# A change to a kernel

A Trainium2 kernel in raw Bass for eight cores. Each change is traced through the code before it is run; then its result is given, and at the end why.

## The inputs

From the reference program:

~~~python
kernel_name = 'mk_flamingo_gated_d4_seqx_r8_32a6c6'
~~~

The reference program's inputs, by name, type and shape, before any split over the cores:

~~~text
x: float32 [16, 64, 512]
ctx_4096: float32 [16, 64, 512]
pos_BxS2: int32 [16, 64]
mask_BxSxS2_ik0: int32 [16, 64, 64]
g_xattn: float32 [4]
g_ffn: float32 [4]
L0_xattn_Wq: float32 [512, 4096]
L0_xattn_Wk: float32 [512, 512]
L0_xattn_Wv: float32 [512, 512]
L0_xattn_Wo: float32 [4096, 512]
L0_ffn_w_gate: float32 [256, 512]
L0_ffn_s_wgate: float32 [256]
L0_ffn_w_up: float32 [256, 512]
L0_ffn_s_wup: float32 [256]
L0_ffn_w_down: float32 [512, 256]
L0_ffn_s_wdown: float32 [512]
L0_ffn_inv_gate: float32 [512]
L0_ffn_inv_up: float32 [512]
L0_ffn_inv_inter: float32 [256]
L1_xattn_Wq: float32 [512, 4096]
L1_xattn_Wk: float32 [512, 1024]
L1_xattn_Wv: float32 [512, 1024]
L1_xattn_Wo: float32 [4096, 512]
L1_ffn_W_org: float32 [512, 512]
L1_ffn_lora_down: float32 [8, 512, 64]
L1_ffn_lora_up: float32 [8, 64, 512]
L1_ffn_lora_keys: float32 [8, 128]
L1_ffn_Wq: float32 [128, 512]
L2_xattn_Wq: float32 [1536, 512]
L2_xattn_Wk: float32 [384, 512]
L2_xattn_Wv: float32 [384, 512]
L2_xattn_Wo: float32 [512, 1536]
L2_ffn_W_base: float32 [512, 512]
L2_ffn_b_base: float32 [512]
L2_ffn_W_router: float32 [8, 512]
L2_ffn_A: float32 [8, 16, 512]
L2_ffn_B: float32 [8, 512, 16]
L3_ffn_w_gate_up: float32 [2752, 512]
L3_ffn_w_down: float32 [512, 1376]
~~~

## The kernel

This version passes the check below. Parts that the changes do not touch are left out, as marked.

~~~python
from contextlib import ExitStack
import numpy as np
import concourse.bass as bass
from concourse import mybir
CORES = 8
P = 128
B, S, D = 16, 64, 512
BC = B // CORES
KC = D // P
G = 4
BANK = 512
HIDDEN = 2.0 ** 64
FAR = -3.0e38
# ... lines 14 to 16 left out
GUESS_SCALE = ROOT_SCALE ** (1 / 3)
ROOT_GUESS = 519895977.0
I0, I3 = 256, 1376
# ... lines 20 to 25 stand in the diff
POSITIONS = 512
SUMMED_BY_DVE = (0,)
HD = (128, 128, 96)
# ... lines 29 to 35 left out
ALU, ACT, AX_X = mybir.AluOpType, mybir.ActivationFunctionType, mybir.AxisListType.X
# ... lines 37 to 43 left out
def signals(step):
    kind = step[0]
# ... lines 46 to 48 left out
        return dict(act=["hi"])
    if kind == "LO":
        return dict(dve=["lo"])
    if kind == "LN":
        root = ["half", "guess", "a", "y", "t", "q", "r"]
        return dict(dve=["z", "stats", "moments"] + root + CENTRED[step[1]] if step[1] in CENTRED else ["stats", "moments"] + root + ["z"])
    if kind == "TURN":
        return dict(pe=["turned"], act=["hi0", "hi1"], dve=["lo"])
    if kind == "SPREAD":
        return dict(act=["spread"])
    if kind == "GATES":
        return dict(act=["gates"])
    if kind == "ROPE":
        return dict(pe=["table"], dve=["table"])
    if kind == "HOT":
        return dict(dve=["pos", "neg", "wrap", "clip", "hot"])
    if kind == "MASK":
        return dict(dve=["magic", "one", "far"])
    if kind == "BLANK":
        return dict(pool=["blank"])
    if kind == "KEYS":
        return dict(pe=["made"]) if step[1] == 1 else dict(pe=["made"], act=["out"])
    if kind == "KROPE":
        return dict(dve=["cosed", "sined"], pool=["out"])
    if kind == "KTURN":
        return dict(pe=["turned"], act=["out"])
    if kind == "VALUES":
        return dict(pe=["made"], act=["out"])
    if kind == "QUERIES":
        return dict(pe=["made"]) if step[1] == 1 else dict(pe=["made"], act=["out"])
    if kind == "QROPE":
        return dict(dve=["cosed", "sined", "out"]) if step[1] in SUMMED_BY_DVE else dict(dve=["cosed", "sined"], pool=["out"])
    if kind == "QTURN":
        return dict(pe=["turned"], act=["out"]) if step[1] == 1 else dict(pe=["turned"], dve=["out"])
    if kind == "SCORES":
        return dict(pe=["made"], dve=["bias"], act=["exp"])
    if kind == "SCALE":
        return dict(dve=["inv"], pool=["p"])
    if kind == "PTURN":
        return dict(pe=["turned"], act=["out"])
    if kind == "PV":
        return dict(pe=["made"], act=["hi"], dve=["lo"])
    if kind == "WO":
        return dict(pe=["made"])
    if kind in ("OUT", "ADD1", "ADD3"):
        return dict(dve=["x"])
    if kind == "QUANT0":
        return dict(pool=["product1"], dve=["product0"] + [w + c for w in ("amax", "scale", "inverse", "q") for c in "01"])
    if kind == "QTURN0":
        return dict(pe=["turned"], act=["out"])
    if kind == "GATE0":
        return dict(pe=["made"], act=["tanh"], dve=["gate", "up", "silu", "gated", "clipped"])
    if kind == "QUANT0I":
        return dict(dve=["product", "amax", "scale", "inverse", "q"])
    if kind == "DOWN0":
        return dict(pe=["made"], dve=["scaled", "x"])
    if kind in ("LORA1", "BASE1", "BASE1LO", "UP1", "BASE2", "BASE2LO"):
        return dict(pe=["made"])
    if kind in ("MEAN1", "ROUTE1"):
        return dict(pe=["made"], dve=["out"])
    if kind == "SCORE1":
        return dict(pe=["made"], act=["exp"], dve=["max", "bias", "inv", "coef"])
    if kind == "COEF1":
        return dict(dve=["out"])
    if kind == "HTURN1":
        return dict(pe=["turned"], act=["hi"], dve=["lo"])
    if kind == "ROUTE2":
        return dict(pe=["made"], dve=["top", "where", "index", "gap", "den", "w1", "w2", "o1", "o2", "w", "hw"], act=["exp"])
    if kind == "BIAS2":
        return dict(pool=["gated", "x"])
    if kind == "HTURN2":
        return dict(pe=["turned"], act=["hi"], dve=["lo"])
# ... lines 121 to 139 stand in the diff
        return dict(pe=["turned"], act=["hi"], dve=["lo"])
    if kind == "DOWN3":
        return dict(pe=["made"])
    raise ValueError(kind)
def banks(step):
    kind = step[0]
    me = lambda bank, who, event: {bank: (who, step, event)}
# ... lines 147 to 153 left out
        bank = "q%d" % (step[2] % 2)
# ... lines 155 to 160 left out
        bank = "q%d" % (step[2] % 2)
# ... lines 162 to 188 left out
    if kind == "HTURN1":
        return me("v", "dve", "lo")
    if kind == "ROUTE2":
        return me("q0", "dve", "hw")
    if kind == "BASE2":
        return {"o": ("dve", ("ADD2",), "x")}
# ... lines 195 to 212 stand in the diff
        return me(("t", "p")[step[1] % 2], "dve", "lo")
    if kind == "DOWN3":
        return {"o": ("dve", ("ADD3",), "x")} if step[1] == 0 else {}
    return {}
def tiles_of(step):
    kind = step[0]
# ... lines 219 to 234 left out
    if kind in ("BASE1", "BASE1LO"):
# ... lines 236 to 240 left out
    if kind in ("BASE2", "BASE2LO"):
# ... lines 242 to 266 left out
FEED0 = """lo lo OUT:0 LN:f0 hi VALUES:1:1 lo hi hi KEYS:1:1 hi hi WARM:p:9:0 hi QUANT0 lo hi QTURN0:0 KROPE:0 lo
    QTURN0:1 lo GATE0 QUANT0I hi hi WARM:p:12:1 KROPE:1 KTURN:0 QTURN0:2 lo DOWN0 KTURN:1 LN:a1 TURN:a1 hi hi lo
# ... lines 269 to 277 stand in the diff
    kind, *rest = word.split(":")
    return (kind, *(int(r) if r.isdigit() else r if r == "ctx" or len(r) == 1 else (r[0], int(r[1])) for r in rest))
# ... lines 280 to 304 left out
    for step in main:
# ... lines 306 to 312 left out
    def split(queue, before=None):
# ... lines 314 to 323 left out
    for step in main:
# ... lines 325 to 336 left out
INPUTS = [("x", D, F32, 0), ("ident", P, F32, 0), ("ctx", D, F32, 1), ("gates", 16, F32, 1), ("pos", P, I32, 8),
          ("rope", POSITIONS // P * 2 * P, F32, 8), ("mask", BC * S, I32, 8), ("ffn0", 3 * D + 3 * I0, F32, 12),
          ("route1", KC * ROUTER + EXPERTS + P, F32, 26), ("bias2", D + 16, F32, 32), ("fourier", 14 * P, F32, 36)]
def build(nc, dram, y):
# ... lines 341 to 343 left out
    for step in steps:
# ... lines 345 to 349 left out
    for step in steps:
        for bank, reader in banks(step).items():
# ... lines 352 to 354 left out
    def at(who, step, event):
        return events[who, step, event]
    with ExitStack() as ctx:
        def sb(name, cols, dt=F32, stack=ctx):
            return stack.enter_context(nc.sbuf_tensor(name, [P, cols], dt))
        def sem(name):
            return ctx.enter_context(nc.semaphore(name))
        done = {e: sem(e + "_done") for e in ENGINES}
        pe_done, act_done, dve_done, pool_done = (done[e] for e in ENGINES)
        loaded = {name: sem("loaded_" + name) for name, *_ in INPUTS}
        tile_in = [sem("tile_in%d" % i) for i in range(RAW_SLOTS)]
        stored = sem("stored")
        x, ctxn, zn = sb("x_sb", D), sb("ctx_sb", D), sb("zn", D)
        zT, ctxT = sb("zT", 2 * KC * P, F32R), sb("ctxT", 2 * KC * P, F32R)
        hid = sb("hid", 2 * KC * BC * 2 * S, F32R)
        ident, gates, tg = sb("ident_sb", P), sb("gates_sb", 16), sb("tanh_gates", 8)
# ... lines 371 to 386 left out
        KT, V = sb("KT", 8 * P, F32, attn), sb("V", 8 * P, F32, attn)
        inner = ExitStack()
        QT = [sb("QT%d" % i, BC * G * S, F32, inner) for i in range(2)]
        prob = [sb("prob%d" % i, BC * (G // 2 * P + S), F32, inner) for i in range(2)]
        PT = sb("PT", G * P, F32, inner)
# ... lines 392 to 395 left out
        q0t, q0 = sb("q0t", 2 * D + I0, F32, ff0), sb("q0", 2 * D + I0, F32, ff0)
        qT0 = sb("qT0", 2 * D + I0, F32R, ff0)
        gu0, th0, in0, y0 = sb("gu0", 2 * I0, F32, ff0), sb("th0", I0, F32, ff0), sb("in0", I0, F32, ff0), sb("y0", D, F32, ff0)
        sc0 = sb("sc0", 16, F32, ff0)
        ff0.close()
        ff1 = ExitStack()
        mean1, same1 = sb("mean1", KC * P, F32, ff1), sb("same1", P, F32, ff1)
        q1, rt1 = sb("q1", P, F32, ff1), sb("rt1", 32, F32, ff1)
        h1, hT1 = sb("h1", D, F32, ff1), sb("hT1", 2 * D, F32R, ff1)
# ... lines 405 to 416 stand in the diff
        hT3 = sb("hT3", 2 * CHUNKS3 * P, F32R)
        bank = {n: ctx.enter_context(nc.psum_tensor("bank_" + n, [P, BANK], F32))
                for n in ("q0", "q1", "t", "s0", "s1", "p", "v", "o")}
        zTv, ctxTv = (t[:, :].rearrange("p (a k t) -> p a k t", a=2, k=KC) for t in (zT, ctxT))
        keys_of = hid[:, :].rearrange("p (a k b c) -> p a k b c", a=2, k=KC, b=BC)
        both_of = hid[:, :].rearrange("p (a k c) -> p a k c", a=2, k=KC)
        splitv = [w[:, :].rearrange("p (a c) -> p a c", a=2) for w in split]
        otv = [o[:, :].rearrange("p (a g b q) -> p a g b q", a=2, g=G, b=BC) for o in OT]
# ... lines 425 to 430 stand in the diff
                 "rope": rope[:, :], "mask": mraw[:, :], "ffn0": inv0[:, :], "route1": route1[:, :], "bias2": bias2[:, :],
                 "fourier": four[:, :]}
        def run(me, handlers):
# ... lines 434 to 438 left out
            def one(step, event):
                count[0] += 1
                assert events[me, step, event] == count[0], (me, step, event)
                return 1
# ... lines 443 to 445 left out
        def _(sp):
            waiting = list(INPUTS)
            offset = 0
            for i in range(len(tiles) + 1):
                while waiting and (waiting[0][3] <= i or i == len(tiles)):
# ... lines 451 to 453 left out
                    sp.dma_start(loads[name], dram[name]).then_inc(loaded[name], 16)
# ... lines 455 to 471 left out
        def _(pe):
            one = counter("pe")
            def bank_free(step, name):
                if bank_before[step, name] is not None:
                    pe.wait_ge(done[bank_before[step, name][0]], at(*bank_before[step, name]))
# ... lines 477 to 484 left out
            def three(out, lhs, rhs, first=True, last=True, lhs_hi=None, lhs_lo=None, rhs_lo=None, part=slice(3)):
# ... lines 486 to 488 left out
                for a, b, lo in passes[part]:
                    if lo is not None:
                        pe.wait_ge(dve_done, lo)
                    for i in range(len(lhs)):
                        if lhs_hi is not None and a == b == 0 and i == len(lhs) // 2:
                            pe.wait_ge(act_done, lhs_hi)
                        mm = pe.matmul(out, lhs[i][a], rhs[i][b], start=first and i == a == b == 0,
# ... lines 496 to 642 left out
            def quantized(out, c, w, w_lo, n, k0, width):
                for a in range(2):
                    if a == 1:
                        pe.wait_ge(dve_done, w_lo)
                    for k in range(n):
                        mm = pe.matmul(out, qT0[:, c * D + k * P:c * D + (k + 1) * P], w[:, a, k * D + k0:k * D + k0 + width],
                                       start=k == 0 and a == 0, stop=k == n - 1 and a == 1)
                return mm
            def gate0(step):
# ... lines 652 to 655 left out
                for c in range(2):
                    mm = quantized(bank["v"][:, c * I0:(c + 1) * I0], c, w, w_lo, KC, c * I0, I0)
# ... lines 658 to 680 left out
            def route2(step):
                from_latents(step, ("route2",), "q0", EXPERTS * RANK + EXPERTS)
            def mean1_(step):
# ... lines 684 to 686 left out
                for k in range(KC):
                    mm = pe.matmul(bank["s0"][:, k * P:(k + 1) * P], zn[:, k * P:(k + 1) * P], same1[:, :], start=True, stop=True)
                mm.then_inc(pe_done, one(step, "made"))
            def route1_(step):
                bank_free(step, "s1")
                pe.wait_ge(dve_done, at("dve", ("MEAN1",), "out"))
                for k in range(KC):
                    mm = pe.matmul(bank["s1"][:, 0:P], route1[:, k * ROUTER:(k + 1) * ROUTER], mean1[:, k * P:(k + 1) * P],
                                   start=k == 0, stop=k == KC - 1)
                mm.then_inc(pe_done, one(step, "made"))
# ... lines 697 to 701 left out
            def h_turn1(step):
                pe.wait_ge(dve_done, at("dve", ("COEF1",), "out"))
                bank_free(step, "v")
                for k in range(KC):
                    mm = pe.transpose(bank["v"][:, k * P:(k + 1) * P], h1[:, k * P:(k + 1) * P], ident[:, :])
                mm.then_inc(pe_done, one(step, "turned"))
            def up1(step):
                w = tile_split(("up1",))
                pe.wait_ge(act_done, at("act", ("HTURN1",), "hi"))
                three(bank["o"][:, :], [[hT1[:, a * D + k * P:a * D + (k + 1) * P] for a in range(2)] for k in range(KC)],
                      [[w[:, a, k * D:(k + 1) * D] for a in range(2)] for k in range(KC)], first=False,
                      lhs_lo=at("dve", ("HTURN1",), "lo")).then_inc(pe_done, one(step, "made"))
            def h_turn2(step):
                pe.wait_ge(dve_done, at("dve", ("ROUTE2",), "hw"))
                bank_free(step, "t")
                pe.transpose(bank["t"][:, 0:P], h2[:, :], ident[:, :]).then_inc(pe_done, one(step, "turned"))
            def add2(step):
                w = tile_split(("up2",))
                pe.wait_ge(act_done, at("act", ("HTURN2",), "hi"))
                three(bank["o"][:, :], [[hT2[:, a * P:(a + 1) * P] for a in range(2)]], [[w[:, a, 0:D] for a in range(2)]], first=False,
# ... lines 722 to 764 stand in the diff
                latents_in = transposed(("f", 3))
                w, w_lo = tile_hi(("gate3", m))
                o, n = GATE_BANKS[m % 3], 2 * gate_columns(m)
                bank_free(step, o)
                three(bank[o][:, 0:n], latents(), [[w[:, a, k * n:(k + 1) * n] for a in range(2)] for k in range(KC)], **latents_in, rhs_lo=w_lo
                      ).then_inc(pe_done, one(step, "made"))
            def h_turn3(step):
                m = step[1]
                pe.wait_ge(dve_done, at("dve", ("GATE3", m), "h"))
                o = ("t", "p")[m % 2]
                bank_free(step, o)
                for i in range(-(-gate_columns(m) // P)):
                    n = chunk_rows(2 * m + i)
                    mm = pe.transpose(bank[o][0:n, i * P:(i + 1) * P], h3[m % 2][:, i * P:i * P + n], ident[:, :])
                mm.then_inc(pe_done, one(step, "turned"))
            def down3(step):
                d = step[1]
                w = tile_split(("down3", d))
# ... lines 783 to 786 left out
                own = range(4 * d, min(4 * d + 4, CHUNKS3))
                hv = hT3[:, :].rearrange("p (a c t) -> p a c t", a=2, c=CHUNKS3)
                three(bank["o"][:, :], [[hv[0:chunk_rows(c), a, c, :] for a in range(2)] for c in own],
                      [[w[0:chunk_rows(c), a, (c % 4) * D:(c % 4 + 1) * D] for a in range(2)] for c in own],
                      d == 0, own[-1] == CHUNKS3 - 1,
                      lhs_lo=at("dve", last, "lo")).then_inc(pe_done, one(step, "made"))
# ... lines 793 to 800 stand in the diff
            def copy(dst, src, step, event, **scaled):
                act.activation(dst, src, ACT.Copy, **scaled).then_inc(act_done, one(step, event))
# ... lines 803 to 808 left out
            def turn(step):
                act.wait_ge(pe_done, at("pe", step, "turned"))
                for h in range(2):
                    own = slice(h * D // 2, (h + 1) * D // 2)
                    copy((ctxT if step[1] == "ctx" else zT)[:, own], bank["t"][:, own], step, "hi%d" % h)
            def spread(step):
                act.wait_ge(dve_done, at("dve", ("TURN", step[1]), "lo"))
# ... lines 816 to 821 left out
            def gate_tanh(step):
                act.wait_ge(loaded["gates"], 16)
# ... lines 824 to 847 left out
            def exp(step):
# ... lines 849 to 855 left out
                for t in range(G):
                    dst = own_keys(prob[g % 2])[:, t // (G // 2), t % (G // 2), :] if lay == 1 else prob[g % 2][:, t * P:(t + 1) * P]
                    c = (g % 2) * G + t
                    ins = act.activation(dst, bank["s%d" % (g % 2)][:, t * n:(t + 1) * n], ACT.Exp, bias=bias[:, c:c + 1], scale=-1.0,
# ... lines 860 to 894 left out
            def route1_exp(step):
                act.wait_ge(dve_done, at("dve", step, "bias"))
                act.activation(rt1[:, 8:16], bank["p"][:, 0:EXPERTS], ACT.Exp, bias=rt1[:, 1:2], scale=float(1.0 / np.sqrt(ROUTER)),
                               accum_out=rt1[:, 2:3]).then_inc(act_done, one(step, "exp"))
            def h_turn1(step):
                act.wait_ge(pe_done, at("pe", step, "turned"))
                copy(hT1[:, 0:D], bank["v"][:, :], step, "hi")
            def route2(step):
                act.wait_ge(dve_done, at("dve", step, "gap"))
                act.activation(rt2[:, 20:21], rt2[:, 19:20], ACT.Exp).then_inc(act_done, one(step, "exp"))
            def h_turn2(step):
# ... lines 906 to 926 stand in the diff
                act.wait_ge(pe_done, at("pe", step, "made"))
                if m:
                    act.wait_ge(dve_done, at("dve", ("GATE3", m - 1), "gated"))
                else:
                    act.wait_ge(dve_done, at("dve", ("LN", ("f", 3)), "tanh"))
                act.activation(th3[:, 0:n], bank[GATE_BANKS[m % 3]][:, 0:n], ACT.Tanh, scale=ln[:, 9:10]).then_inc(act_done, one(step, "tanh"))
            hv3 = hT3[:, :].rearrange("p (a c) -> p a c", a=2)
            def h_turn3(step):
                m = step[1]
                n, rows = -(-gate_columns(m) // P) * P, chunk_rows(2 * m)
                act.wait_ge(pe_done, at("pe", step, "turned"))
# ... lines 938 to 945 stand in the diff
            def then(step, event, ins):
                ins.then_inc(dve_done, one(step, event))
                dve.wait_ge(dve_done, at("dve", step, event))
            root, scaled_gate, half_root, half_square, row_sum = ln[:, 12:13], ln[:, 9:10], ln[:, 9:10], ln[:, 15:16], ln[:, 16:17]
            def gated_add(step, src, scalar):
                dve.scalar_tensor_tensor(x[:, :], src, scalar, x[:, :], ALU.mult, ALU.add, accum_out=row_sum).then_inc(dve_done, one(step, "x"))
            def split_lo(step):
                _, i, h = step
                dve.wait_ge(act_done, at("act", ("HI", i, h), "hi"))
                w = splitv[i % SPLIT_SLOTS]
# ... lines 956 to 962 stand in the diff
                    dve.wait_ge(loaded["x"], 16)
                else:
                    dve.wait_ge(dve_done, at("dve", X_FROM[tag], "x"))
                if tag in CENTRED:
                    dve.tensor_scalar(zn[:, :], x[:, :], float(D), row_sum, ALU.mult, ALU.subtract).then_inc(dve_done, one(step, "z"))
                then(step, "stats", dve.bn_stats(ln[:, 0:6], x[:, :]))
# ... lines 969 to 998 left out
            def rope_hot(step):
# ... lines 1000 to 1006 left out
                for c in range(POSITIONS // P):
                    ins = dve.tensor_scalar(hot[:, c * P:(c + 1) * P], pf, gates[:, 8 + c:9 + c], None, ALU.is_equal)
# ... lines 1009 to 1015 left out
                dve.tensor_copy(one_r[:, :], ident[:, :]).then_inc(dve_done, one(step, "one"))
# ... lines 1017 to 1107 left out
            def gate0(step):
                dve.wait_ge(pe_done, at("pe", step, "made"))
                for c, event in enumerate(("gate", "up")):
                    own = slice(c * I0, (c + 1) * I0)
# ... lines 1112 to 1129 left out
                dve.tensor_copy(mean1[:, :], bank["s0"][:, :]).then_inc(dve_done, one(step, "out"))
            def route1_(step):
                dve.wait_ge(pe_done, at("pe", step, "made"))
                dve.tensor_copy(q1[:, :], bank["s1"][:, 0:P]).then_inc(dve_done, one(step, "out"))
# ... lines 1134 to 1143 left out
                dve.tensor_tensor(per_expert(h1[:, :]), per_expert(bank["q0"][:, :]),
                                  rt1[:, 16:24].unsqueeze(2).broadcast_to([P, EXPERTS, RANK1]), ALU.mult).then_inc(dve_done, one(step, "out"))
            def h_turn1(step):
# ... lines 1147 to 1151 left out
            def route2(step):
                n, rt, b = EXPERTS * RANK, rt2, bank["q0"]
                dve.wait_ge(pe_done, at("pe", step, "made"))
                dve.wait_ge(loaded["bias2"], 16)
# ... lines 1156 to 1159 left out
                dve.wait_ge(act_done, at("act", step, "exp"))
# ... lines 1161 to 1163 left out
                for i in range(2):
                    dve.tensor_scalar(rt[:, 32 + 8 * i:40 + 8 * i], bias2[:, D:D + EXPERTS], rt[:, 16 + i:17 + i],
                                      rt[:, 22 + i:23 + i], ALU.is_equal, ALU.mult).then_inc(dve_done, one(step, "o%d" % (i + 1)))
                dve.wait_ge(dve_done, at("dve", step, "o2"))
                then(step, "w", dve.tensor_tensor(rt[:, 48:56], rt[:, 32:40], rt[:, 40:48], ALU.add))
                dve.scalar_tensor_tensor(h2[:, :].rearrange("p (e r) -> p e r", e=EXPERTS), b[:, 0:n].rearrange("p (e r) -> p e r", e=EXPERTS), 2.0,
                                         rt[:, 48:56].unsqueeze(2).broadcast_to([P, EXPERTS, RANK]), ALU.mult, ALU.mult).then_inc(dve_done, one(step, "hw"))
            def h_turn2(step):
                dve.wait_ge(act_done, at("act", step, "hi"))
                dve.tensor_tensor(hT2[:, P:2 * P], bank["t"][:, 0:P], f(hT2[:, 0:P]), ALU.subtract).then_inc(dve_done, one(step, "lo"))
            def add2(step):
                dve.wait_ge(pe_done, at("pe", step, "made"))
# ... lines 1176 to 1213 stand in the diff
                n, b = gate_columns(m), bank[GATE_BANKS[m % 3]]
                dve.wait_ge(act_done, at("act", step, "tanh"))
                if m >= 2:
                    dve.wait_ge(pe_done, at("pe", ("HTURN3", m - 2), "turned"))
                then(step, "gated", dve.scalar_tensor_tensor(t3[:, 0:n], th3[:, 0:n], 1.0, b[:, 0:n], ALU.add, ALU.mult))
                then(step, "h", dve.scalar_tensor_tensor(h3[m % 2][:, 0:n], t3[:, 0:n], half_square, b[:, n:2 * n], ALU.mult, ALU.mult))
            hv3 = hT3[:, :].rearrange("p (a c) -> p a c", a=2)
            def h_turn3(step):
# ... lines 1222 to 1224 left out
                own = slice(m * GATE3, m * GATE3 + n)
                dve.tensor_tensor(hv3[0:rows, 1, own], bank[("t", "p")[m % 2]][0:rows, 0:n], f(hv3[0:rows, 0, own]), ALU.subtract
                                  ).then_inc(dve_done, one(step, "lo"))
            def add3(step):
                dve.wait_ge(pe_done, at("pe", ("DOWN3", (CHUNKS3 - 1) // 4), "made"))
                gated_add(step, bank["o"][:, :], tg[:, 7:8])
# ... lines 1231 to 1237 stand in the diff
            one = counter("pool")
            def blank(step):
                pool.wait_ge(dve_done, at("dve", ("DOWN0",), "x"))
                for i in range(2):
                    ins = pool.memset(prob[i][:, :], 0.0)
                ins.then_inc(pool_done, one(step, "blank"))
            def rotated(step, dst, free):
# ... lines 1245 to 1247 left out
                pool.tensor_tensor(dst[:, :], turned[0][:, :], turned[1][:, :], ALU.add).then_inc(pool_done, one(step, "out"))
# ... lines 1249 to 1255 left out
            def scale_probs(step):
                _, lay, g = step
                pool.wait_ge(dve_done, at("dve", step, "inv"))
                pr = own_keys(prob[g % 2]) if lay == 1 else blocks(prob[g % 2][:, 0:G * P], P)
                inv = blocks(sinv[:, (g % 2) * G:(g % 2 + 1) * G], 1).broadcast_to(pr.shape)
                pool.tensor_tensor(pr, pr, inv, ALU.mult).then_inc(pool_done, one(step, "p"))
# ... lines 1262 to 1273 left out
def constants():
    inv = (1.0 / np.float32(10000.0) ** (np.arange(0, P, 2, dtype=np.float32) / np.float32(P))).astype(np.float32)
# ... lines 1276 to 1279 left out
    def fourier(n):
# ... lines 1281 to 1285 left out
        swap = np.concatenate([imag[:, fc], real[:, fs]], 1)
        swap[:, [0, h]] = 0.0
        wc = np.where((fc == 0) | (fc == h), 1.0, 2.0)[:, None] / n
        same = np.concatenate([wc * np.cos(a)[fc], (2.0 / n) * np.cos(a)[fs]], 0)
# ... lines 1290 to 1295 left out
    fwd, swap, same, cross = fourier(2 * S)
# ... lines 1297 to 1324 left out
        kind = name[0]
        if kind in ("q", "k", "v"):
# ... lines 1327 to 1371 left out
    for core in range(CORES):
        own = slice(core * BC, (core + 1) * BC)
        mask = a["mask_BxSxS2_ik0"][own].transpose(1, 0, 2).reshape(S, BC * S)
        cores.append(dict(every, x=a["x"][own].reshape(P, D), ctx=a["ctx_4096"][own].reshape(P, D),
                          pos=rows(a["pos_BxS2"][own].reshape(-1)), mask=np.concatenate([mask] * (P // S), 0)))
# ... lines 1377 to 1387 left out
~~~

## The check

Each version is built for the chip and then run in the instruction-level simulator with its race detector on. The run must end, and the outputs must be finite and agree with the reference within bounds. A version can fail by a data race, a semaphore race, a deadlock, NaN or inf, wrong values, a read of memory that it has not written, or a refusal by the build. The simulator fills memory that was never written with NaN and refuses most reads of bytes that still belong to an earlier tile.

## Change 1, to the kernel above

~~~diff
--- before.py
+++ after.py
@@ -20,6 +20,9 @@
 EXPERTS, RANK, RANK1, ROUTER = 8, 16, 64, 128
 GATE3 = 256
 GATE_BANKS = ("q0", "q1", "s0")
+SPECTRA3, LAGS_BANKS, TURNED3, MIX_BANKS = ("q0", "s0"), ("q1", "s1"), ("t", "q0"), (("p", "v"), ("s0", "q1"))
+MIX_COLS = D // 2
+N3 = MIX_COLS // S
 TILES3 = -(-I3 // GATE3)
 CHUNKS3 = -(-I3 // P)
 CENTRED = {("a", 1): ["table"], ("f", 1): ["gate", "same"], ("f", 2): ["gate"], ("f", 3): ["tanh", "gated"]}
@@ -121,19 +124,25 @@
     if kind == "ADD2":
         return dict(pe=["made"], dve=["x"])
     if kind == "CONTEXT3":
-        return dict(pe=["k", "kswap", "v0", "v1"], act=["v0", "v1"])
+        return dict(pe=["made"], act=["out"])
+    if kind == "VALUES3":
+        return dict(pe=["made"], act=["v0", "v1"])
     if kind == "FORWARD3":
-        return dict(pe=["q"], act=["q"], dve=["same", "swap"])
+        return dict(pe=["q"], dve=["products"])
     if kind == "INVERSE3":
-        return dict(pe=["corr"], act=["corr"])
+        return dict(pe=["corr"])
+    if kind == "TOP3":
+        return dict(dve=["top", "drop", "shift"], act=["terms", "exp"])
     if kind == "LAGS3":
-        return dict(dve=["top", "shift", "rest", "weights", "sum", "inv", "w"], act=["exp"])
+        return dict(dve=["rest", "sum", "inv", "weights", "w"])
     if kind == "WTURN3":
         return dict(pe=["turned"], act=["out"])
     if kind == "MIX3":
-        return dict(pe=["w0", "s0", "w1", "s1"], dve=["w0", "s0", "w1", "s1"])
+        return dict(pe=["made"], dve=["p0", "p1"])
     if kind == "RESULT3":
-        return dict(pe=["made"], dve=["x"])
+        return dict(pe=["made"])
+    if kind == "JOIN3":
+        return dict(dve=["x"])
     if kind == "GATE3":
         return dict(pe=["made"], act=["tanh"], dve=["gated", "h"])
     if kind == "HTURN3":
@@ -195,18 +204,19 @@
     if kind == "HTURN2":
         return me("t", "dve", "lo")
     if kind == "CONTEXT3":
-        return {"s0": ("dve", ("FORWARD3",), "same"), "s1": ("dve", ("FORWARD3",), "swap"),
-                "p": ("act", step, "v0"), "v": ("act", step, "v1")}
+        return me("s%d" % step[1], "act", "out")
+    if kind == "VALUES3":
+        return {"p": ("act", step, "v0"), "v": ("act", step, "v1")}
     if kind == "FORWARD3":
-        return me("q0", "act", "q")
+        return me(SPECTRA3[step[1]], "dve", "products")
     if kind == "INVERSE3":
-        return me("q1", "act", "corr")
+        return {LAGS_BANKS[step[1]]: ("dve", ("LAGS3", step[1]), "rest")}
     if kind == "WTURN3":
-        return me("t", "act", "out")
+        return me(TURNED3[step[1]], "act", "out")
     if kind == "MIX3":
-        return {"q0": ("dve", step, "w0"), "q1": ("dve", step, "s0"), "s0": ("dve", step, "w1"), "s1": ("dve", step, "s1")}
+        return {MIX_BANKS[step[1]][b]: ("dve", step, "p%d" % b) for b in range(BC)}
     if kind == "RESULT3":
-        return me("o", "dve", "x")
+        return {"o": ("dve", ("JOIN3",), "x")} if step[1] == 0 else {}
     if kind == "GATE3":
         return me(GATE_BANKS[step[1] % 3], "dve", "h")
     if kind == "HTURN3":
@@ -269,9 +279,9 @@
     lo"""
 FEED1 = """OUT:1 LN:f1 WARM:v:11:3 TURN:f1 hi lo MEAN1 lo LORA1 hi hi ROUTE1 SCORE1 COEF1 BASE1 HTURN1 lo BASE1LO hi hi
     lo UP1 WARM:v:15:4 ADD1 LN:a2 TURN:a2 lo lo lo hi"""
-FEED2 = """CONTEXT3 OUT:2 LN:f2 BIAS2 TURN:f2 ROUTE2 hi BASE2 HTURN2 hi lo BASE2LO ADD2 WARM:v:16:5"""
-MIX = """hi LN:a3 lo hi FORWARD3 lo WARM:v:4:6 hi hi INVERSE3 WARM:v:28:7 lo LAGS3 WTURN3 lo lo MIX3 lo lo RESULT3
-    WARM:v:7:8"""
+FEED2 = """OUT:2 LN:f2 BIAS2 CONTEXT3:0 TURN:f2 CONTEXT3:1 ROUTE2 hi BASE2 VALUES3 HTURN2 hi lo BASE2LO ADD2 WARM:v:16:5"""
+MIX = """hi LN:a3 lo hi FORWARD3:0 FORWARD3:1 lo INVERSE3:0 INVERSE3:1 hi hi TOP3:0 LAGS3:0 TOP3:1 WTURN3:0 MIX3:0 lo
+    LAGS3:1 WTURN3:1 RESULT3:0 MIX3:1 lo lo lo lo RESULT3:1 JOIN3 WARM:v:7:8"""
 FEED3 = """LN:f3 TURN:f3 GATE3:0 hi hi lo GATE3:1 hi hi lo lo GATE3:2 lo HTURN3:0 hi hi lo GATE3:3 hi hi lo lo HTURN3:1
     lo GATE3:4 HTURN3:2 hi GATE3:5 HTURN3:3 hi DOWN3:0 lo lo HTURN3:4 DOWN3:1 HTURN3:5 ADD3 DOWN3:2"""
 def step_of(word):
@@ -405,12 +415,13 @@
         ff1.close()
         attn.close()
         l3 = ExitStack()
-        va3 = [sb("va3_%d" % i, D, F32, l3) for i in range(2)]
+        va3, ka3 = sb("va3", 2 * D, F32, l3), sb("ka3", 2 * D, F32, l3)
         ff2 = ExitStack()
         h2, hT2, rt2, ix2 = sb("h2", P, F32, ff2), sb("hT2", 2 * P, F32R, ff2), sb("rt2", 64, F32, ff2), sb("ix2", 8, U32, ff2)
         ff2.close()
-        qa3, pr3, co3, ex3 = sb("qa3", D, F32, l3), sb("pr3", 6 * D, F32, l3), sb("co3", D, F32, l3), sb("ex3", D, F32, l3)
+        pr3, mix3, ex3 = sb("pr3", 2 * D, F32, l3), sb("mix3", 4 * D, F32, l3), sb("ex3", D, F32, l3)
         w3, wT3, top3, sm3 = sb("w3", D, F32, l3), sb("wT3", D, F32, l3), sb("top3", 64, F32, l3), sb("sm3", 16, F32, l3)
+        terms3 = sb("terms3", 64, F32, l3)
         l3.close()
         th3, t3 = sb("th3", GATE3), sb("t3", GATE3)
         h3 = [sb("h3_%d" % i, GATE3) for i in range(2)]
@@ -425,6 +436,10 @@
         f = lambda t: t.bitcast(F32)
         own_keys = lambda t: t[:, :].rearrange("p (b c) -> p b c", b=BC)[:, :, 0:G // 2 * P].rearrange("p b (j k) -> p b j k", j=G // 2)[:, :, :, 0:S]
         blocks = lambda t, n: t.rearrange("p (b j k) -> p b j k", b=BC, k=n)
+        spectra = lambda t, h: t[:, :].rearrange("p (i c) -> p i c", i=2)[:, :, h * MIX_COLS:(h + 1) * MIX_COLS]
+        pair = lambda t: t.rearrange("p (i c) -> p i c", i=2)
+        twice = lambda t: t.unsqueeze(1).broadcast_to([P, 2, MIX_COLS])
+        per_lag = lambda t, h: t[:, h * MIX_COLS:(h + 1) * MIX_COLS].rearrange("p (n t) -> p n t", t=S)
         heads = lambda t, lay: t[:, 0:G * HD[lay]].rearrange("p (g d) -> p g d", g=G)
         scale_of = lambda lay: float(1.0 / np.sqrt(HD[lay]))
         loads = {"ident": ident[:, :], "ctx": ctxn[:, :], "x": x[:, :], "gates": gates[:, :], "pos": pos[:, 0:P].bitcast(I32),
@@ -722,43 +737,61 @@
                       lhs_lo=at("dve", ("HTURN2",), "lo")).then_inc(pe_done, one(step, "made"))
             FO = lambda i: four[:, i * P:(i + 1) * P]
             def context3(step):
+                i = step[1]
                 pe.wait_ge(loaded["fourier"], 16)
-                for o, i, event in (("s0", 0, "k"), ("s1", 1, "kswap"), ("p", 4, "v0"), ("v", 5, "v1")):
+                bank_free(step, "s%d" % i)
+                pe.matmul(bank["s%d" % i][:, :], FO(i), ctxn[:, :], start=True, stop=True).then_inc(pe_done, one(step, "made"))
+            def values3(step):
+                pe.wait_ge(loaded["fourier"], 16)
+                for b, o in enumerate(("p", "v")):
                     bank_free(step, o)
-                    pe.matmul(bank[o][:, :], FO(i), ctxn[:, :], start=True, stop=True).then_inc(pe_done, one(step, event))
+                    own = slice(b * S, (b + 1) * S)
+                    mm = pe.matmul(bank[o][:, :], FO(4 + b)[own, :], ctxn[own, :], start=True, stop=True)
+                mm.then_inc(pe_done, one(step, "made"))
             def forward3(step):
+                h = step[1]
                 pe.wait_ge(dve_done, at("dve", ("LN", ("a", 3)), "z"))
-                bank_free(step, "q0")
-                pe.matmul(bank["q0"][:, :], FO(0), zn[:, :], start=True, stop=True).then_inc(pe_done, one(step, "q"))
+                bank_free(step, SPECTRA3[h])
+                pe.matmul(bank[SPECTRA3[h]][:, 0:MIX_COLS], FO(0), zn[:, h * MIX_COLS:(h + 1) * MIX_COLS], start=True, stop=True).then_inc(pe_done, one(step, "q"))
             def inverse3(step):
-                pe.wait_ge(dve_done, at("dve", ("FORWARD3",), "swap"))
-                bank_free(step, "q1")
-                for c in range(KC):
+                h = step[1]
+                pe.wait_ge(dve_done, at("dve", ("FORWARD3", h), "products"))
+                bank_free(step, LAGS_BANKS[h])
+                for c in range(MIX_COLS // P):
                     for i in range(2):
-                        mm = pe.matmul(bank["q1"][:, c * P:(c + 1) * P], pr3[:, (4 + i) * D + c * P:(4 + i) * D + (c + 1) * P], FO(2 + i),
-                                       start=i == 0, stop=i == 1)
+                        k = (2 * h + i) * MIX_COLS + c * P
+                        mm = pe.matmul(bank[LAGS_BANKS[h]][:, c * P:(c + 1) * P], pr3[:, k:k + P], FO(2 + i), start=i == 0, stop=i == 1)
                 mm.then_inc(pe_done, one(step, "corr"))
             def weights_turn3(step):
-                pe.wait_ge(dve_done, at("dve", ("LAGS3",), "w"))
-                bank_free(step, "t")
-                for c in range(KC):
-                    mm = pe.transpose(bank["t"][:, c * P:(c + 1) * P], w3[:, c * P:(c + 1) * P], ident[:, :])
+                h = step[1]
+                pe.wait_ge(dve_done, at("dve", ("LAGS3", h), "w"))
+                bank_free(step, TURNED3[h])
+                for c in range(MIX_COLS // P):
+                    own = slice(h * MIX_COLS + c * P, h * MIX_COLS + (c + 1) * P)
+                    mm = pe.transpose(bank[TURNED3[h]][:, c * P:(c + 1) * P], w3[:, own], ident[:, :])
                 mm.then_inc(pe_done, one(step, "turned"))
-            def mix3(step):
-                pe.wait_ge(act_done, at("act", ("WTURN3",), "out"))
-                for b in range(2):
-                    for i, name in enumerate("ws"):
-                        o = ("q0", "q1", "s0", "s1")[2 * b + i]
-                        bank_free(step, o)
-                        pe.matmul(bank[o][:, :], FO(6 + 2 * i + b), wT3[:, :], start=True, stop=True
-                                  ).then_inc(pe_done, one(step, "%s%d" % (name, b)))
+            def mix3_(step):
+                h = step[1]
+                pe.wait_ge(act_done, at("act", ("WTURN3", h), "out"))
+                for b in range(BC):
+                    bank_free(step, MIX_BANKS[h][b])
+                for i in range(2):
+                    for b in range(BC):
+                        own = slice(b * S, (b + 1) * S)
+                        mm = pe.matmul(bank[MIX_BANKS[h][b]][:, i * MIX_COLS:(i + 1) * MIX_COLS], FO(6 + 2 * i + b)[own, :],
+                                       wT3[own, h * MIX_COLS:(h + 1) * MIX_COLS], start=True, stop=True)
+                mm.then_inc(pe_done, one(step, "made"))
             def result3(step):
-                bank_free(step, "o")
-                for b in range(2):
-                    for i, name in enumerate("ws"):
-                        pe.wait_ge(dve_done, at("dve", ("MIX3",), "%s%d" % (name, b)))
-                        mm = pe.matmul(bank["o"][:, :], FO(10 + 2 * b + i), pr3[:, (2 * b + i) * D:(2 * b + i + 1) * D],
-                                       start=b + i == 0, stop=b + i == 2)
+                h = step[1]
+                if h == 0:
+                    bank_free(step, "o")
+                pe.wait_ge(dve_done, at("dve", ("MIX3", h), "p1"))
+                for i in range(2):
+                    for b in range(BC):
+                        own = slice(b * S, (b + 1) * S)
+                        k = ((2 * h + b) * 2 + i) * MIX_COLS
+                        mm = pe.matmul(bank["o"][own, h * MIX_COLS:(h + 1) * MIX_COLS], FO(10 + 2 * b + i)[:, own],
+                                       mix3[:, k:k + MIX_COLS], start=i == 0, stop=i == 1)
                 mm.then_inc(pe_done, one(step, "made"))
             def gate3(step):
                 m = step[1]
@@ -793,8 +826,8 @@
             run("pe", dict(WARM=warm, TURN=turn, ROPE=rope_tables, KEYS=keys, KTURN=keys_turn, VALUES=values, QUERIES=queries, QTURN=queries_turn,
                            SCORES=scores, PTURN=probs_turn, PV=probs_values, WO=output, QTURN0=quants_turn, GATE0=gate0, DOWN0=down0,
                            LORA1=lora1, MEAN1=mean1_, ROUTE1=route1_, SCORE1=score1, BASE1=base1, BASE1LO=base1_lo, HTURN1=h_turn1, UP1=up1, ROUTE2=route2, BASE2=base2, BASE2LO=base2_lo,
-                           HTURN2=h_turn2, ADD2=add2, CONTEXT3=context3, FORWARD3=forward3, INVERSE3=inverse3, WTURN3=weights_turn3,
-                           MIX3=mix3, RESULT3=result3, GATE3=gate3, HTURN3=h_turn3, DOWN3=down3))
+                           HTURN2=h_turn2, ADD2=add2, CONTEXT3=context3, VALUES3=values3, FORWARD3=forward3, INVERSE3=inverse3, WTURN3=weights_turn3,
+                           MIX3=mix3_, RESULT3=result3, GATE3=gate3, HTURN3=h_turn3, DOWN3=down3))
         @block.scalar
         def _(act):
             one = counter("act")
@@ -906,21 +939,25 @@
                 act.wait_ge(pe_done, at("pe", step, "turned"))
                 copy(hT2[:, 0:P], bank["t"][:, 0:P], step, "hi")
             def context3(step):
+                i = step[1]
+                act.wait_ge(pe_done, at("pe", step, "made"))
+                copy(ka3[:, i * D:(i + 1) * D], bank["s%d" % i][:, :], step, "out")
+            def values3(step):
+                act.wait_ge(pe_done, at("pe", step, "made"))
                 for b, o in enumerate(("p", "v")):
-                    act.wait_ge(pe_done, at("pe", step, "v%d" % b))
-                    copy(va3[b][:, :], bank[o][:, :], step, "v%d" % b)
-            def forward3(step):
-                act.wait_ge(pe_done, at("pe", step, "q"))
-                copy(qa3[:, :], bank["q0"][:, :], step, "q")
-            def inverse3(step):
-                act.wait_ge(pe_done, at("pe", step, "corr"))
-                copy(co3[:, :], bank["q1"][:, :], step, "corr")
-            def lags3(step):
+                    copy(va3[:, b * D:(b + 1) * D], bank[o][:, :], step, "v%d" % b)
+            def top3_(step):
+                h = step[1]
+                own = slice(h * 8 * N3, (h + 1) * 8 * N3)
+                act.wait_ge(dve_done, at("dve", step, "drop"))
+                act.activation(terms3[:, own], terms3[:, own], ACT.Exp).then_inc(act_done, one(step, "terms"))
                 act.wait_ge(dve_done, at("dve", step, "shift"))
-                act.activation(ex3[:, :], ex3[:, :], ACT.Exp).then_inc(act_done, one(step, "exp"))
+                act.activation(ex3[:, h * MIX_COLS:(h + 1) * MIX_COLS], ex3[:, h * MIX_COLS:(h + 1) * MIX_COLS], ACT.Exp
+                               ).then_inc(act_done, one(step, "exp"))
             def weights_turn3(step):
+                h = step[1]
                 act.wait_ge(pe_done, at("pe", step, "turned"))
-                copy(wT3[:, :], bank["t"][:, :], step, "out")
+                copy(wT3[:, h * MIX_COLS:(h + 1) * MIX_COLS], bank[TURNED3[h]][:, 0:MIX_COLS], step, "out")
             def gate3(step):
                 m = step[1]
                 n = gate_columns(m)
@@ -938,8 +975,8 @@
                 copy(hv3[0:rows, 0, m * GATE3:m * GATE3 + n], bank[("t", "p")[m % 2]][0:rows, 0:n], step, "hi")
             run("act", dict(HI=split_hi, TURN=turn, SPREAD=spread, GATES=gate_tanh, KEYS=keys, KTURN=keys_turn, VALUES=values, QUERIES=queries,
                             SCORES=exp, PTURN=probs_turn, PV=probs_values, QTURN0=quants_turn, QTURN=queries_turn, GATE0=gate0,
-                            SCORE1=route1_exp, HTURN1=h_turn1, ROUTE2=route2, HTURN2=h_turn2, CONTEXT3=context3, FORWARD3=forward3,
-                            INVERSE3=inverse3, LAGS3=lags3, WTURN3=weights_turn3, GATE3=gate3, HTURN3=h_turn3))
+                            SCORE1=route1_exp, HTURN1=h_turn1, ROUTE2=route2, HTURN2=h_turn2, CONTEXT3=context3, VALUES3=values3,
+                            TOP3=top3_, WTURN3=weights_turn3, GATE3=gate3, HTURN3=h_turn3))
         @block.vector
         def _(dve):
             one = counter("dve")
@@ -956,7 +993,7 @@
                 dve.tensor_tensor(w[:, 1, half(i, h)], raw[i % RAW_SLOTS][:, half(i, h)], f(w[:, 0, half(i, h)]), ALU.subtract
                                   ).then_inc(dve_done, one(step, "lo"))
             X_FROM = {("f", 0): ("OUT", 0), ("a", 1): ("DOWN0",), ("f", 1): ("OUT", 1), ("a", 2): ("ADD1",), ("f", 2): ("OUT", 2),
-                      ("a", 3): ("ADD2",), ("f", 3): ("RESULT3",)}
+                      ("a", 3): ("ADD2",), ("f", 3): ("JOIN3",)}
             def norm(step):
                 tag = step[1]
                 if tag == ("a", 0):
@@ -1176,38 +1213,53 @@
                 dve.wait_ge(pool_done, at("pool", ("BIAS2",), "x"))
                 gated_add(step, bank["o"][:, :], scaled_gate)
             def forward3(step):
-                dve.wait_ge(act_done, at("act", step, "q"))
-                for i, (o, event) in enumerate((("s0", "same"), ("s1", "swap"))):
-                    dve.wait_ge(pe_done, at("pe", ("CONTEXT3",), ("k", "kswap")[i]))
-                    dve.tensor_tensor(pr3[:, (4 + i) * D:(5 + i) * D], bank[o][:, :], qa3[:, :], ALU.mult).then_inc(dve_done, one(step, event))
+                h = step[1]
+                for i in range(2):
+                    dve.wait_ge(act_done, at("act", ("CONTEXT3", i), "out"))
+                dve.wait_ge(pe_done, at("pe", step, "q"))
+                dve.tensor_tensor(pair(pr3[:, 2 * h * MIX_COLS:2 * (h + 1) * MIX_COLS]), spectra(ka3, h),
+                                  twice(bank[SPECTRA3[h]][:, 0:MIX_COLS]), ALU.mult).then_inc(dve_done, one(step, "products"))
+            def top3_(step):
+                h = step[1]
+                corr = bank[LAGS_BANKS[h]]
+                dve.wait_ge(pe_done, at("pe", ("INVERSE3", h), "corr"))
+                for n in range(h * N3, (h + 1) * N3):
+                    ins = dve.max(top3[:, 8 * n:8 * n + 8], corr[:, (n % N3) * S:(n % N3 + 1) * S])
+                then(step, "top", ins)
+                own = slice(h * 8 * N3, (h + 1) * 8 * N3)
+                lead = lambda width: top3[:, own.start:own.stop:8].unsqueeze(2).broadcast_to([P, N3, width])
+                dve.tensor_tensor(terms3[:, own].rearrange("p (n k) -> p n k", k=8), top3[:, own].rearrange("p (n k) -> p n k", k=8), lead(8),
+                                  ALU.subtract).then_inc(dve_done, one(step, "drop"))
+                dve.tensor_tensor(per_lag(ex3, h), per_lag(corr, 0), lead(S), ALU.subtract).then_inc(dve_done, one(step, "shift"))
             def lags3(step):
-                n = D // S
-                per_channel = lambda t: t.rearrange("p (c t) -> p c t", c=n)
-                dve.wait_ge(act_done, at("act", ("INVERSE3",), "corr"))
-                for c in range(n):
-                    ins = dve.max(top3[:, 8 * c:8 * c + 8], co3[:, c * S:(c + 1) * S])
-                then(step, "top", ins)
-                lead = top3[:, 0:8 * n:8].unsqueeze(2).broadcast_to([P, n, S])
-                dve.tensor_tensor(per_channel(ex3[:, :]), per_channel(co3[:, :]), lead, ALU.subtract).then_inc(dve_done, one(step, "shift"))
-                for c in range(n):
-                    ins = dve.match_replace(w3[:, c * S:(c + 1) * S], top3[:, 8 * c:8 * c + 8], co3[:, c * S:(c + 1) * S], FAR)
+                h = step[1]
+                corr = bank[LAGS_BANKS[h]]
+                own = slice(h * N3, (h + 1) * N3)
+                inv = slice(8 + h * N3, 8 + (h + 1) * N3)
+                dve.wait_ge(dve_done, at("dve", ("TOP3", h), "top"))
+                for n in range(own.start, own.stop):
+                    ins = dve.match_replace(w3[:, n * S:(n + 1) * S], top3[:, 8 * n:8 * n + 8], corr[:, (n % N3) * S:(n % N3 + 1) * S], FAR)
                 ins.then_inc(dve_done, one(step, "rest"))
-                dve.wait_ge(dve_done, at("dve", step, "rest"))
-                dve.wait_ge(act_done, at("act", step, "exp"))
-                then(step, "weights", dve.scalar_tensor_tensor(w3[:, :], w3[:, :], FAR, ex3[:, :], ALU.is_equal, ALU.mult))
-                then(step, "sum", dve.tensor_reduce(sm3[:, 0:n], per_channel(w3[:, :]), AX_X, ALU.add))
-                then(step, "inv", dve.reciprocal(sm3[:, 8:8 + n], sm3[:, 0:n]))
-                dve.tensor_tensor(per_channel(w3[:, :]), per_channel(w3[:, :]), sm3[:, 8:8 + n].unsqueeze(2).broadcast_to([P, n, S]), ALU.mult
+                dve.wait_ge(act_done, at("act", ("TOP3", h), "terms"))
+                dve.tensor_reduce(sm3[:, own], terms3[:, 8 * own.start:8 * own.stop].rearrange("p (n k) -> p n k", k=8), AX_X, ALU.add
+                                  ).then_inc(dve_done, one(step, "sum"))
+                dve.wait_ge(dve_done, at("dve", step, "sum"))
+                dve.reciprocal(sm3[:, inv], sm3[:, own]).then_inc(dve_done, one(step, "inv"))
+                dve.wait_ge(act_done, at("act", ("TOP3", h), "exp"))
+                w = w3[:, h * MIX_COLS:(h + 1) * MIX_COLS]
+                then(step, "weights", dve.scalar_tensor_tensor(w, w, FAR, ex3[:, h * MIX_COLS:(h + 1) * MIX_COLS], ALU.is_equal, ALU.mult))
+                dve.tensor_tensor(per_lag(w3, h), per_lag(w3, h), sm3[:, inv].unsqueeze(2).broadcast_to([P, N3, S]), ALU.mult
                                   ).then_inc(dve_done, one(step, "w"))
-            def mix3(step):
-                for b in range(2):
-                    dve.wait_ge(act_done, at("act", ("CONTEXT3",), "v%d" % b))
-                    for i, name in enumerate("ws"):
-                        dve.wait_ge(pe_done, at("pe", step, "%s%d" % (name, b)))
-                        dve.tensor_tensor(pr3[:, (2 * b + i) * D:(2 * b + i + 1) * D], bank[("q0", "q1", "s0", "s1")[2 * b + i]][:, :],
-                                          va3[b][:, :], ALU.mult).then_inc(dve_done, one(step, "%s%d" % (name, b)))
-            def result3(step):
+            def mix3_(step):
+                h = step[1]
                 dve.wait_ge(pe_done, at("pe", step, "made"))
+                for b in range(BC):
+                    dve.wait_ge(act_done, at("act", ("VALUES3",), "v%d" % b))
+                    k, v = (2 * h + b) * 2 * MIX_COLS, b * D + h * MIX_COLS
+                    dve.tensor_tensor(pair(mix3[:, k:k + 2 * MIX_COLS]), pair(bank[MIX_BANKS[h][b]][:, :]), twice(va3[:, v:v + MIX_COLS]), ALU.mult
+                                      ).then_inc(dve_done, one(step, "p%d" % b))
+            def join3(step):
+                dve.wait_ge(pe_done, at("pe", ("RESULT3", 1), "made"))
                 gated_add(step, bank["o"][:, :], tg[:, 3:4])
             def gate3(step):
                 m = step[1]
@@ -1231,7 +1283,7 @@
             run("dve", dict(LO=split_lo, LN=norm, TURN=turn, HOT=rope_hot, ROPE=rope_table, MASK=mask, KROPE=keys_rope, QROPE=queries_rope,
                             QTURN=queries_turn, SCORES=scores, SCALE=inverse_sums, PV=probs_values, OUT=out, QUANT0=quant0, GATE0=gate0,
                             QUANT0I=quant0_inner, DOWN0=down0, MEAN1=mean1_, ROUTE1=route1_, SCORE1=score1, COEF1=coef1, HTURN1=h_turn1, ADD1=add1, ROUTE2=route2,
-                            HTURN2=h_turn2, ADD2=add2, FORWARD3=forward3, LAGS3=lags3, MIX3=mix3, RESULT3=result3, GATE3=gate3,
+                            HTURN2=h_turn2, ADD2=add2, FORWARD3=forward3, TOP3=top3_, LAGS3=lags3, MIX3=mix3_, JOIN3=join3, GATE3=gate3,
                             HTURN3=h_turn3, ADD3=add3))
         @block.gpsimd
         def _(pool):
~~~

### Trace

1. Hunks in the diff's order.
 - Constants: `SPECTRA3, LAGS_BANKS, TURNED3, MIX_BANKS`, `MIX_COLS` = 256, `N3` = 4.
 - `signals`: new events for CONTEXT3, VALUES3, FORWARD3, INVERSE3, TOP3, LAGS3, MIX3, RESULT3, JOIN3.
 - `banks`: last readers of s0, s1, p, v, q0, q1, t, o.
 - Feeds: FEED2 and MIX reordered, WARM 6 and 7 dropped.
 - Allocation: `va3`, `ka3`, `pr3`, `mix3`, `terms3` in l3; `qa3`, `co3` gone.
 - Views `spectra`, `pair`, `twice`, `per_lag`.
 - PE handlers: half-width work, with K=64 or M=64 slices.
 - ACT handlers: copies into ka3 and va3, two exps in TOP3.
 - DVE handlers: TOP3, LAGS3, MIX3, JOIN3; `X_FROM` names JOIN3.
 - Dispatch tables.

2. Event order. `one` asserts the count against `signals`. TOP3 on DVE issues top, drop, shift; the list is `["top", "drop", "shift"]`. ACT issues terms, exp. LAGS3 issues rest, sum, inv, weights, w, as listed. MIX3 gives p0, p1. VALUES3 gives one PE "made" and ACT v0, v1. RESULT3 has only a PE event and JOIN3 only a DVE "x". All agree. Removed names such as `("FORWARD3",)` do not recur in the printed lines. In MIX the fillers number 4 `hi` and 7 `lo` on both sides; FEED2 also keeps its fillers.

3. Space. l3 was 1024+512+3072+512+512+512+512+64+16 = 6736 columns; now 1024+1024+1024+2048+512+512+512+64+16+64 = 6800, or 256 bytes more. It starts where attn starts. KT and V (2048) plus ff0 (three of 1280, then 512+256+256+512+16) reach at least 7440 columns from the same base. The peak does not move because of l3.

4. Does ka3 overwrite attention data still being read? ka3 lies 4 to 8 KiB above the attn base, and ACT writes it in CONTEXT3:0. That copy waits on PE "made", and CONTEXT3:0 now follows OUT:2 in the feed. The PE writes in program order after the output projection, whose inputs depend on the scores and probabilities. The old va3 copies stood before OUT:2 in the feed; the new place is later. The consumers of attention scratch precede that projection.

5. ff2 moves up to sit under pr3. hT2 is read by PE in ADD2. DVE writes pr3 only after `dve.wait_ge(pe_done, at("pe", step, "q"))` of FORWARD3, later on PE than ADD2. MATMULs finish in program order per the Trainium skill's TensorE page, so the reads are over. th3, t3, h3 and hT3 overlay va3, ka3, pr3 and mix3; they are written after LN:f3, which follows JOIN3 and so RESULT3:1.

6. CONTEXT3 and VALUES3. i=0 fills s0, i=1 fills s1; ACT copies to `ka3[:, 0:512]` and `[512:1024]`. VALUES3 contracts partitions 0–63 into p and 64–127 into v. Could two row tiles hit one bank? The Trainium skill's PSUM page calls that a collision within a bank and quadrant; here p and v differ. Starts 0 and 64 are legal tile rows. WARM:v:16:5 then writes v: ADD2 on PE has waited on ACT HTURN2 "hi", which follows v1 in ACT's order, so v has been read whatever the unseen WARM code waits on.

7. FORWARD3. h=0 uses q0, h=1 uses s0. `bank_free` for s0 waits on CONTEXT3:0 "out". DVE waits on both ka3 copies and on "q". The inputs are ka3 with stride 512 and a repeated PSUM view: only one tensor input from PSUM. The output is pr3 0..511, then 512..1023. INVERSE3 reads k = (2h+i)*256 + c*128: for h=1, i=1, c=1 this is 896..1023. Writer and reader agree. Within a bank, column block c=0 finishes before c=1 sets `start`, so clearing the bits harms nothing.

8. Lag banks. INVERSE3 writes q1 and s1. DVE reads them in max, shift and match_replace, the last being "rest", which `banks` names. The next writer of q1 is MIX3:1, which waits for LAGS3:0 rest. The copy to co3 went together with its ACT wait; TOP3 waits directly on PE "corr". VectorE may read PSUM, and the Trainium skill exempts the MATCH_REPLACE pair from the one-PSUM-input rule.

9. TOP3 indices. h=0: n = 0..3, top3 columns 0..31. h=1: n = 4..7, columns 32..63, corr columns (n%4)*64 up to 192..255. `lead` takes top3 with step 8, four values. The "drop" result is top3 minus the maximum, after `then(step, "top", ins)`. ACT's exps wait on drop and on shift. All 64 terms3 columns are written by DVE before ACT reads them.

10. LAGS3. Is w3 read before match_replace lands? "weights" has no wait named rest. The wait on "sum" has a higher count on the same semaphore, and rest is incremented earlier on that FIFO engine, so it covers rest. Is inv ready for the last multiply? `then(step, "weights", ...)` waits for a count above inv. The reduce waits on ACT terms; weights waits on ACT exp. The sum of eight exponentials equals the former sum over the eight replaced positions, ties included, since eight entries are replaced. sm3 uses 0..3, 4..7 and 8..11, 12..15 of 16.

11. WTURN3 uses t, then q0 after products0. MIX3:0 writes p and v, MIX3:1 s0 and q1. Each bank receives both matmuls from one row tile: b=0 from rows 0–63, b=1 from 64–127. Restricting the rows needs the dropped rows of FO(4..9) to be zero. The constants' lines are left out, but the old per-batch products could not have kept the batches apart unless they were zero. The same holds for the columns of FO(10..13).

12. RESULT3, accumulation. o takes partitions 0–63 and 64–127, columns 0..255 for h=0. Order: b=0 start, b=1 start, b=0 add, b=1 add. Does the second start clear the first group's bits? The PSUM page says the zero region is the bank times the quadrants written; these are quadrants 0–1 and 2–3, so no. For h=1, start clears bits of finished h=0 columns, not data. All 512 columns are then read by JOIN3 after RESULT3:1. mix3 index ((2h+b)*2+i)*256 matches DVE's (2h+b)*512 + i*256; the top is 2048 = 4D.

13. Deadlock. DVE: products0, products1, TOP3:0, LAGS3:0, TOP3:1, MIX3:0, LAGS3:1, MIX3:1, JOIN3. ACT: TOP3:0, TOP3:1, WTURN3:0, WTURN3:1. PE: F0, F1, I0, I1, W0, M0, W1, R0, M1, R1. DVE MIX3:0 needs M0, which needs ACT W0, which needs ACT TOP3:1, which needs DVE TOP3:1, already ahead of MIX3:0. LAGS3:1 needs ACT terms1, earlier still. M1 needs ACT W1, which needs W1 on PE, ahead of R0. No cycle appears.

14. Later layers: GATE3 waits on q0 (ACT WTURN3:1), q1 and s0 (MIX3:1); `banks` derives these. zn is rewritten only after JOIN3.

15. Weighing: no fault is found. The riskiest access is the paired accumulation in bank o on half the partitions, closed by the quadrant-wise zero region and `start=i == 0`. What remains open are unseen constants and the builder's handling of 64-row slices. The forecast is a pass.

Verdict before the run: it passes the check (chance of passing: 85 in 100).

### Result

The version passed the check.

## Why change 1 passed

A near version failed with a data race:

~~~text
PsumBankConflict: PSUM bank conflict (core 0): DVE READ(bank_q0) and the earlier PE WRITE(bank_q0) both use PSUM bank 0, partitions 0-31, and nothing orders them: the earlier instruction is PE instruction #1172 and engine DVE is only synchronized with PE instructions through #1171.
Prior Instruction I-1864 :  PE Matmult wait:S[dve_done]>=341 out=[dt.float32@bank_q0_set+256:[[512, 128], [1, 256]]] in=[dt.float32@zn_set+256:[[512, 128], [1, 256]], dt.float32@four_set:[[1792, 128], [1, 128]]] start_tensor_calc=True stop_tensor_calc=True tile_size=(128, 128) tile_position=(0, 0)  update:S[pe_done]++1
[cut]
~~~

From that version to this one (the hunks that bear on the fault; 2 others are left out):

~~~diff
--- before.py
+++ after.py
@@ -21,5 +21,5 @@
 GATE3 = 256
 GATE_BANKS = ("q0", "q1", "s0")
-MIX_BANKS = (("s0", "s1"), ("p", "v"))
+SPECTRA3, LAGS_BANKS, TURNED3, MIX_BANKS = ("q0", "s0"), ("q1", "s1"), ("t", "q0"), (("p", "v"), ("s0", "q1"))
 MIX_COLS = D // 2
 N3 = MIX_COLS // S
@@ -209,9 +209,9 @@
         return {"p": ("act", step, "v0"), "v": ("act", step, "v1")}
     if kind == "FORWARD3":
-        return {"q0": ("dve", ("FORWARD3", 1), "products")} if step[1] == 0 else {}
+        return me(SPECTRA3[step[1]], "dve", "products")
     if kind == "INVERSE3":
-        return {"q1": ("dve", ("LAGS3", 1), "rest")} if step[1] == 0 else {}
+        return {LAGS_BANKS[step[1]]: ("dve", ("LAGS3", step[1]), "rest")}
     if kind == "WTURN3":
-        return {"t": ("act", ("WTURN3", 1), "out")} if step[1] == 0 else {}
+        return me(TURNED3[step[1]], "act", "out")
     if kind == "MIX3":
         return {MIX_BANKS[step[1]][b]: ("dve", step, "p%d" % b) for b in range(BC)}
@@ -752,27 +752,22 @@
                 h = step[1]
                 pe.wait_ge(dve_done, at("dve", ("LN", ("a", 3)), "z"))
-                own = slice(h * MIX_COLS, (h + 1) * MIX_COLS)
-                if h == 0:
-                    bank_free(step, "q0")
-                pe.matmul(bank["q0"][:, own], FO(0), zn[:, own], start=True, stop=True).then_inc(pe_done, one(step, "q"))
+                bank_free(step, SPECTRA3[h])
+                pe.matmul(bank[SPECTRA3[h]][:, 0:MIX_COLS], FO(0), zn[:, h * MIX_COLS:(h + 1) * MIX_COLS], start=True, stop=True).then_inc(pe_done, one(step, "q"))
             def inverse3(step):
                 h = step[1]
                 pe.wait_ge(dve_done, at("dve", ("FORWARD3", h), "products"))
-                if h == 0:
-                    bank_free(step, "q1")
+                bank_free(step, LAGS_BANKS[h])
                 for c in range(MIX_COLS // P):
-                    o = h * MIX_COLS + c * P
                     for i in range(2):
                         k = (2 * h + i) * MIX_COLS + c * P
-                        mm = pe.matmul(bank["q1"][:, o:o + P], pr3[:, k:k + P], FO(2 + i), start=i == 0, stop=i == 1)
+                        mm = pe.matmul(bank[LAGS_BANKS[h]][:, c * P:(c + 1) * P], pr3[:, k:k + P], FO(2 + i), start=i == 0, stop=i == 1)
                 mm.then_inc(pe_done, one(step, "corr"))
             def weights_turn3(step):
                 h = step[1]
                 pe.wait_ge(dve_done, at("dve", ("LAGS3", h), "w"))
-                if h == 0:
-                    bank_free(step, "t")
+                bank_free(step, TURNED3[h])
                 for c in range(MIX_COLS // P):
                     own = slice(h * MIX_COLS + c * P, h * MIX_COLS + (c + 1) * P)
-                    mm = pe.transpose(bank["t"][:, own], w3[:, own], ident[:, :])
+                    mm = pe.transpose(bank[TURNED3[h]][:, c * P:(c + 1) * P], w3[:, own], ident[:, :])
                 mm.then_inc(pe_done, one(step, "turned"))
             def mix3_(step):
@@ -963,6 +958,5 @@
                 h = step[1]
                 act.wait_ge(pe_done, at("pe", step, "turned"))
-                own = slice(h * MIX_COLS, (h + 1) * MIX_COLS)
-                copy(wT3[:, own], bank["t"][:, own], step, "out")
+                copy(wT3[:, h * MIX_COLS:(h + 1) * MIX_COLS], bank[TURNED3[h]][:, 0:MIX_COLS], step, "out")
             def gate3(step):
                 m = step[1]
@@ -1225,10 +1219,11 @@
                 dve.wait_ge(pe_done, at("pe", step, "q"))
                 dve.tensor_tensor(pair(pr3[:, 2 * h * MIX_COLS:2 * (h + 1) * MIX_COLS]), spectra(ka3, h),
-                                  twice(bank["q0"][:, h * MIX_COLS:(h + 1) * MIX_COLS]), ALU.mult).then_inc(dve_done, one(step, "products"))
+                                  twice(bank[SPECTRA3[h]][:, 0:MIX_COLS]), ALU.mult).then_inc(dve_done, one(step, "products"))
             def top3_(step):
-                h, corr = step[1], bank["q1"]
+                h = step[1]
+                corr = bank[LAGS_BANKS[h]]
                 dve.wait_ge(pe_done, at("pe", ("INVERSE3", h), "corr"))
                 for n in range(h * N3, (h + 1) * N3):
-                    ins = dve.max(top3[:, 8 * n:8 * n + 8], corr[:, n * S:(n + 1) * S])
+                    ins = dve.max(top3[:, 8 * n:8 * n + 8], corr[:, (n % N3) * S:(n % N3 + 1) * S])
                 then(step, "top", ins)
                 own = slice(h * 8 * N3, (h + 1) * 8 * N3)
~~~

The easiest place to break is the overlap of the two halves. The PE issues `FORWARD3:0 FORWARD3:1` back to back, so the second matmul can run while DVE reads the first half's spectra. `SPECTRA3` puts the halves in q0 and s0, and `bank[SPECTRA3[h]][:, 0:MIX_COLS]` writes each in its own bank.

The near version kept both halves in q0: its matmul wrote `bank["q0"][:, own]` and called `bank_free` only for h == 0. The message names that pair: the PE matmul I-1864 writes `bank_q0_set+256` from `zn_set+256`, so it is FORWARD3:1, and the engine DVE, synchronized only through #1171, reads bank_q0. Of the DVE reads of q0 from that point on, only the h = 0 products multiply waits for FORWARD3:0 and not for FORWARD3:1, so it is that read. Its columns 0 to 255 are disjoint from the write, but the rule, given by the message and by the Trainium skill's PSUM page, goes by bank and partitions, not by address.

q1 and t were shared between halves in the same way. `LAGS_BANKS` and `TURNED3` part them, and `me(SPECTRA3[step[1]], "dve", "products")` with its siblings gives each half its own reader for `bank_free`. The message, as far as it is printed, does not name those two.

The trace in hindsight. The forecast was right. Step 7 decided it through q0 for h=0 and s0 for h=1, with step 8 for q1 and s1 and step 11 for t and q0; step 7 did not say that one shared bank would collide despite disjoint columns. Step 15 ranks the accumulation in bank o as riskiest, while the near version's run points at the banks shared by halves. Step 11 rested partly on left-out lines: the constants. The result settles, for the simulator, the zero rows of the Fourier constants, the 64-row slices and the accumulation in o. On a chip these are not run.

To carry over. When a step is split into halves so that one engine fills the second while another reads the first, check that the halves lie in different PSUM banks, or at least in different quadrants, and that each half's bank wait names its own last reader; disjoint columns of one bank do not suffice.
